# Cross-term gather moved to the SP queue in two DMAs, with the field classes reordered to S, E, D and the weight set-up rewritten to match

A Trainium2 kernel in raw Bass, reviewed for correctness before it was run.

## The reference

~~~python
import numpy as np
import jax
import jax.numpy as jnp
def _softmax(x, axis=-1):
    return jax.nn.softmax(x, axis=axis)
def _gelu(x):
    return jax.nn.gelu(x, approximate=True)
def _silu(x):
    return jax.nn.silu(x)
def _sigmoid(x):
    return jax.nn.sigmoid(x)
def _layernorm(x, axis=-1, eps=1e-05):
    m = jnp.mean(x, axis=axis, keepdims=True)
    v = jnp.var(x, axis=axis, keepdims=True)
    return (x - m) / jnp.sqrt(v + eps)
def _scatter_add(tgt, idx, src, axis=0):
    return tgt.at[idx].add(src)
def _segment_sum(src, seg, n):
    return jax.ops.segment_sum(src, seg, n)
kernel_name = 'mk_dlrm_tower_d1_rec_r8_b82193'
def setup_inputs(seed: int=0):
    np.random.seed(seed)
    _w = jnp.asarray
    def _rec_inputs():
        import jax
        import jax.numpy as jnp
        _tk = jax.random.key(seed)
        dense_ctx = jax.random.normal(jax.random.fold_in(_tk, 190), (2048, 16), jnp.float32)
        ids = jnp.stack([jax.random.randint(jax.random.fold_in(_tk, 200 + f), (2048,), 0, v, jnp.int32) for f, v in enumerate([1000, 1250, 12500, 125000, 12500, 1000, 1000, 1000, 12500, 125000, 12500, 1250, 1000, 1250, 12500, 1250, 125000, 12500, 1000, 12500, 125000, 12500, 125000, 12500, 12500, 1000])], axis=1)
        tbl_0 = 0.05 * jax.random.normal(jax.random.fold_in(_tk, 500 + 0), (1000, 32), jnp.float32)
        tbl_1 = 0.05 * jax.random.normal(jax.random.fold_in(_tk, 500 + 1), (1250, 32), jnp.float32)
        tbl_2 = 0.05 * jax.random.normal(jax.random.fold_in(_tk, 500 + 2), (12500, 32), jnp.float32)
        tbl_3 = 0.05 * jax.random.normal(jax.random.fold_in(_tk, 500 + 3), (125000, 32), jnp.float32)
        tbl_4 = 0.05 * jax.random.normal(jax.random.fold_in(_tk, 500 + 4), (12500, 32), jnp.float32)
        tbl_5 = 0.05 * jax.random.normal(jax.random.fold_in(_tk, 500 + 5), (1000, 32), jnp.float32)
        tbl_6 = 0.05 * jax.random.normal(jax.random.fold_in(_tk, 500 + 6), (1000, 32), jnp.float32)
        tbl_7 = 0.05 * jax.random.normal(jax.random.fold_in(_tk, 500 + 7), (1000, 32), jnp.float32)
        tbl_8 = 0.05 * jax.random.normal(jax.random.fold_in(_tk, 500 + 8), (12500, 32), jnp.float32)
        tbl_9 = 0.05 * jax.random.normal(jax.random.fold_in(_tk, 500 + 9), (125000, 32), jnp.float32)
        tbl_10 = 0.05 * jax.random.normal(jax.random.fold_in(_tk, 500 + 10), (12500, 32), jnp.float32)
        tbl_11 = 0.05 * jax.random.normal(jax.random.fold_in(_tk, 500 + 11), (1250, 32), jnp.float32)
        tbl_12 = 0.05 * jax.random.normal(jax.random.fold_in(_tk, 500 + 12), (1000, 32), jnp.float32)
        tbl_13 = 0.05 * jax.random.normal(jax.random.fold_in(_tk, 500 + 13), (1250, 32), jnp.float32)
        tbl_14 = 0.05 * jax.random.normal(jax.random.fold_in(_tk, 500 + 14), (12500, 32), jnp.float32)
        tbl_15 = 0.05 * jax.random.normal(jax.random.fold_in(_tk, 500 + 15), (1250, 32), jnp.float32)
        tbl_16 = 0.05 * jax.random.normal(jax.random.fold_in(_tk, 500 + 16), (125000, 32), jnp.float32)
        tbl_17 = 0.05 * jax.random.normal(jax.random.fold_in(_tk, 500 + 17), (12500, 32), jnp.float32)
        tbl_18 = 0.05 * jax.random.normal(jax.random.fold_in(_tk, 500 + 18), (1000, 32), jnp.float32)
        tbl_19 = 0.05 * jax.random.normal(jax.random.fold_in(_tk, 500 + 19), (12500, 32), jnp.float32)
        tbl_20 = 0.05 * jax.random.normal(jax.random.fold_in(_tk, 500 + 20), (125000, 32), jnp.float32)
        tbl_21 = 0.05 * jax.random.normal(jax.random.fold_in(_tk, 500 + 21), (12500, 32), jnp.float32)
        tbl_22 = 0.05 * jax.random.normal(jax.random.fold_in(_tk, 500 + 22), (125000, 32), jnp.float32)
        tbl_23 = 0.05 * jax.random.normal(jax.random.fold_in(_tk, 500 + 23), (12500, 32), jnp.float32)
        tbl_24 = 0.05 * jax.random.normal(jax.random.fold_in(_tk, 500 + 24), (12500, 32), jnp.float32)
        tbl_25 = 0.05 * jax.random.normal(jax.random.fold_in(_tk, 500 + 25), (1000, 32), jnp.float32)
        _rk = jax.random.fold_in(_tk, 7)
        W_top1 = 0.0606339 * jax.random.normal(jax.random.fold_in(_tk, 801), (272, 512), jnp.float32)
        W_top2 = 0.0441942 * jax.random.normal(jax.random.fold_in(_tk, 802), (512, 256), jnp.float32)
        W_top3 = 0.0625 * jax.random.normal(jax.random.fold_in(_tk, 803), (256, 1), jnp.float32)
        b_top1 = jnp.zeros((512,), jnp.float32)
        b_top2 = jnp.zeros((256,), jnp.float32)
        return (dense_ctx, ids, tbl_0, tbl_1, tbl_2, tbl_3, tbl_4, tbl_5, tbl_6, tbl_7, tbl_8, tbl_9, tbl_10, tbl_11, tbl_12, tbl_13, tbl_14, tbl_15, tbl_16, tbl_17, tbl_18, tbl_19, tbl_20, tbl_21, tbl_22, tbl_23, tbl_24, tbl_25, W_top1, b_top1, W_top2, b_top2, W_top3)
    dense_ctx, ids, tbl_0, tbl_1, tbl_2, tbl_3, tbl_4, tbl_5, tbl_6, tbl_7, tbl_8, tbl_9, tbl_10, tbl_11, tbl_12, tbl_13, tbl_14, tbl_15, tbl_16, tbl_17, tbl_18, tbl_19, tbl_20, tbl_21, tbl_22, tbl_23, tbl_24, tbl_25, W_top1, b_top1, W_top2, b_top2, W_top3 = _rec_inputs()
    def _L0_rec_setup():
        import jax, jax.numpy as jnp
        import numpy as np
        M_FIELDS = 26
        H1 = 128
        H2 = 128
        BATCH = 256
        EMB_K = 32
        def _cin_layer(x_prev, x0, W, b):
            return jnp.einsum('bik,bjk,hij->bhk', x_prev, x0, W) + b[None, :, None]
        key = jax.random.key(seed)
        k0, k1, k2, k3, k4 = jax.random.split(key, 5)
        inputs = jax.random.normal(k0, (BATCH, M_FIELDS, EMB_K), dtype=jnp.float32)
        W1 = jax.random.normal(k1, (H1, M_FIELDS, M_FIELDS), dtype=jnp.float32) * 0.05
        b1 = jax.random.normal(k2, (H1,), dtype=jnp.float32) * 0.05
        W2 = jax.random.normal(k3, (H2, H1, M_FIELDS), dtype=jnp.float32) * 0.05
        b2 = jax.random.normal(k4, (H2,), dtype=jnp.float32) * 0.05
        return {'inputs': inputs, 'W1': W1, 'b1': b1, 'W2': W2, 'b2': b2}
    _L0_rec_all = _L0_rec_setup()
    _L0_rec_in = {k: v for k, v in _L0_rec_all.items() if k in ('W1', 'b1', 'W2', 'b2')}
    del _L0_rec_all
    return {'dense_ctx': dense_ctx, 'ids': ids, 'tbl_0': tbl_0, 'tbl_1': tbl_1, 'tbl_2': tbl_2, 'tbl_3': tbl_3, 'tbl_4': tbl_4, 'tbl_5': tbl_5, 'tbl_6': tbl_6, 'tbl_7': tbl_7, 'tbl_8': tbl_8, 'tbl_9': tbl_9, 'tbl_10': tbl_10, 'tbl_11': tbl_11, 'tbl_12': tbl_12, 'tbl_13': tbl_13, 'tbl_14': tbl_14, 'tbl_15': tbl_15, 'tbl_16': tbl_16, 'tbl_17': tbl_17, 'tbl_18': tbl_18, 'tbl_19': tbl_19, 'tbl_20': tbl_20, 'tbl_21': tbl_21, 'tbl_22': tbl_22, 'tbl_23': tbl_23, 'tbl_24': tbl_24, 'tbl_25': tbl_25, 'W_top1': W_top1, 'b_top1': b_top1, 'W_top2': W_top2, 'b_top2': b_top2, 'W_top3': W_top3, 'L0_rec_W1': _L0_rec_in['W1'], 'L0_rec_b1': _L0_rec_in['b1'], 'L0_rec_W2': _L0_rec_in['W2'], 'L0_rec_b2': _L0_rec_in['b2']}
def reference(dense_ctx, ids, tbl_0, tbl_1, tbl_2, tbl_3, tbl_4, tbl_5, tbl_6, tbl_7, tbl_8, tbl_9, tbl_10, tbl_11, tbl_12, tbl_13, tbl_14, tbl_15, tbl_16, tbl_17, tbl_18, tbl_19, tbl_20, tbl_21, tbl_22, tbl_23, tbl_24, tbl_25, W_top1, b_top1, W_top2, b_top2, W_top3, L0_rec_W1, L0_rec_b1, L0_rec_W2, L0_rec_b2):
    import jax
    import jax.numpy as jnp
    def _L0_rec_ref(inputs, W1, b1, W2, b2):
        import jax, jax.numpy as jnp
        import numpy as np
        M_FIELDS = 26
        H1 = 128
        H2 = 128
        BATCH = 256
        EMB_K = 32
        def _cin_layer(x_prev, x0, W, b):
            return jnp.einsum('bik,bjk,hij->bhk', x_prev, x0, W) + b[None, :, None]
        x1 = _cin_layer(inputs, inputs, W1, b1)
        x2 = _cin_layer(x1, inputs, W2, b2)
        res = jnp.concatenate([x1, x2], axis=1)
        return jnp.sum(res, axis=-1)
    e = jnp.stack([tbl_0[ids[:, 0]], tbl_1[ids[:, 1]], tbl_2[ids[:, 2]], tbl_3[ids[:, 3]], tbl_4[ids[:, 4]], tbl_5[ids[:, 5]], tbl_6[ids[:, 6]], tbl_7[ids[:, 7]], tbl_8[ids[:, 8]], tbl_9[ids[:, 9]], tbl_10[ids[:, 10]], tbl_11[ids[:, 11]], tbl_12[ids[:, 12]], tbl_13[ids[:, 13]], tbl_14[ids[:, 14]], tbl_15[ids[:, 15]], tbl_16[ids[:, 16]], tbl_17[ids[:, 17]], tbl_18[ids[:, 18]], tbl_19[ids[:, 19]], tbl_20[ids[:, 20]], tbl_21[ids[:, 21]], tbl_22[ids[:, 22]], tbl_23[ids[:, 23]], tbl_24[ids[:, 24]], tbl_25[ids[:, 25]]], axis=1)
    z = _L0_rec_ref(e, L0_rec_W1, L0_rec_b1, L0_rec_W2, L0_rec_b2)
    z = z.reshape(z.shape[0], -1)
    h = jnp.concatenate([z, dense_ctx], axis=1)
    h = jnp.maximum(h @ W_top1 + b_top1, 0.0)
    h = jnp.maximum(h @ W_top2 + b_top2, 0.0)
    y = h @ W_top3
    return y
_drawn_inputs = setup_inputs
def setup_inputs(seed=0):
    import zlib
    import numpy as np
    out = dict(_drawn_inputs(seed))
    spreads = {'b_top1': (0.0, 2.0), 'b_top2': (0.0, 0.8)}
    factors = {'tbl_0': 8.0,
     'tbl_1': 8.0,
     'tbl_2': 8.0,
     'tbl_3': 8.0,
     'tbl_4': 8.0,
     'tbl_5': 8.0,
     'tbl_6': 8.0,
     'tbl_7': 8.0,
     'tbl_8': 8.0,
     'tbl_9': 8.0,
     'tbl_10': 8.0,
     'tbl_11': 8.0,
     'tbl_12': 8.0,
     'tbl_13': 8.0,
     'tbl_14': 8.0,
     'tbl_15': 8.0,
     'tbl_16': 8.0,
     'tbl_17': 8.0,
     'tbl_18': 8.0,
     'tbl_19': 8.0,
     'tbl_20': 8.0,
     'tbl_21': 7.665,
     'tbl_22': 8.0,
     'tbl_23': 8.0,
     'tbl_24': 8.0,
     'tbl_25': 8.0,
     'L0_rec_W1': 8.0,
     'L0_rec_W2': 4.12,
     'dense_ctx': 5.868}
    for name, (base, spread) in spreads.items():
        noise = np.random.default_rng([zlib.crc32(name.encode()), seed]).standard_normal(out[name].shape)
        drawn = base * np.exp(spread * noise) if base else spread * noise
        out[name] = jnp.asarray(drawn.astype(out[name].dtype))
    for name, factor in factors.items():
        out[name] = (out[name] * factor).astype(out[name].dtype)
    return out
~~~

## The kernel before

This version passed the check below.

~~~python
from contextlib import ExitStack
import concourse.bass as bass
from concourse import mybir
F32 = mybir.dt.float32
I32 = mybir.dt.int32
ALU = mybir.AluOpType
ACT = mybir.ActivationFunctionType
B = 2048
NF = 26
K = 32
H = 128
DN = 16
M1, M2 = 512, 256
NS, ND, NE = 11, 9, 6
S0, D0, E0 = 0, NS, NS + ND
NC = ND + NE
def tri(n):
    return n * (n + 1) // 2
SS0 = 0
DD0 = SS0 + tri(NS)
ONE0 = DD0 + tri(ND)
XD0 = ONE0 + 1
R0 = XD0 + ND
SE0 = 0
EE0 = SE0 + NS * NE
R1 = EE0 + tri(NE)
C0, C1 = NF + 1, NC + 1
NCOL = C0 + C1
RXS, RXE = NS * ND, NE * ND
ZXS, ZXE = NCOL, NCOL + 1
NT = NCOL + 2
P = 128
U = P // K
TILE = 128
G = TILE // U
HG = G // 2
QG = HG // 2
PAIR = 2 * TILE
NPAIR = B // PAIR
LAST = NPAIR - 1
BANK = 512
XS, XD = 0, NS + (NS - 1) // 2
XE = XD + ND + (ND - 1) // 2
SLOTS = XE + NE + (NE - 1) // 2
VS, VC = NS * NF, NC * NC
VB = VS + VC
VL = VB + 1
assert VL <= BANK
def cyclic_parts(n):
    for d in range(n // 2 + 1):
        last = n // 2 if 2 * d == n else n
        unwrapped = min(n - d, last)
        yield d * n, 0, d, unwrapped, d
        if last > unwrapped:
            yield d * n + unwrapped, unwrapped, 0, last - unwrapped, d
def view(tensor, p0, p1, offset, dims):
    base = tensor[p0:p1, offset:offset + 1]
    return bass.AP(base.tensor, base.offset, [list(base.ap[0])] + [list(d) for d in dims])
def build(nc, t):
    with ExitStack() as ctx:
        def sb(name, shape, dt=F32):
            return ctx.enter_context(nc.sbuf_tensor(name, shape, dt))
        def pb(name, n):
            return ctx.enter_context(nc.psum_tensor(name, [P, n * BANK], F32))
        def sem(name):
            return ctx.enter_context(nc.semaphore(name))
        region_a = sb("region_a", [P, max((NF + 1) * VL, NCOL * PAIR)])
        V = region_a
        W1S = NF * VL
        SUMS = 0
        NPROD = HG * 2 * P
        prod = sb("prod", [P, 2 * NPROD])
        PROD = [0, NPROD]
        w2_sb = prod[:, NPROD:NPROD + NF * H]
        W1_RAW = NPROD + NF * H
        NDIAG = HG * U * C0
        diag = sb("diag", [P, 2 * NDIAG])
        DIAG = [0, NDIAG]
        TOPW = 8 * PAIR
        region_b = sb("region_b", [P, max(NT * P, TOPW + 3 * M1 + 4 * M2)])
        WROW = region_b
        z_sb = region_b[:, 0:2 * PAIR]
        h1_sb = region_b[:, 2 * PAIR:6 * PAIR]
        h2_sb = region_b[:, 6 * PAIR:8 * PAIR]
        wt1 = region_b[:, TOPW:TOPW + 2 * M1]
        wt1d = region_b[0:DN, TOPW + 2 * M1:TOPW + 3 * M1]
        wt2 = region_b[:, TOPW + 3 * M1:TOPW + 3 * M1 + 4 * M2]
        weights = sb("weights", [P, NT * H])
        index = [sb(f"index{n}", [P, NF], I32) for n in range(2)]
        rows = [sb(f"rows{n}", [P, NF * K]) for n in range(2)]
        x = [sb(f"x{n}", [P, SLOTS * G]) for n in range(2)]
        wt3 = sb("wt3", [P, 2])
        bt1 = sb("bt1", [P, 4])
        bt2 = sb("bt2", [P, 2])
        b2 = sb("b2", [P, 1])
        b2k = sb("b2k", [P, 1])
        ident = sb("ident", [P, P])
        turn = sb("turn", [1, 2])
        cross_s = sb("cross_s", [RXS, PAIR])
        cross_e = sb("cross_e", [RXE, PAIR])
        side = sb("side", [64, B])
        YP = 32
        sum_ps = [pb(f"sum_ps{n}", 3) for n in range(2)]
        gen = [pb(f"gen{n}", 1) for n in range(2)]
        index_in = [sem(f"index_in{n}") for n in range(2)]
        gathered = [sem(f"gathered{n}") for n in range(2)]
        w1_in, w2_in, ident_in = sem("w1_in"), sem("w2_in"), sem("ident_in")
        small_in, top_in = sem("small_in"), sem("top_in")
        turns = sem("turns")
        ident0 = sem("ident0")
        w1_sum, w1_ready = sem("w1_sum"), sem("w1_ready")
        v_summed, v_saved = sem("v_summed"), sem("v_saved")
        wrow_first, wrow_ready = sem("wrow_first"), sem("wrow_ready")
        w_turned, w_saved = sem("w_turned"), sem("w_saved")
        diag_zero, diag_set = sem("diag_zero"), sem("diag_set")
        x_ready = sem("x_ready")
        prod_ready = sem("prod_ready")
        diag_ready = sem("diag_ready")
        summed = sem("summed")
        sums_saved = sem("sums_saved")
        sums0_saved = sem("sums0_saved")
        cross_in = sem("cross_in")
        z_summed, z_saved = sem("z_summed"), sem("z_saved")
        h1_summed, h1_saved = sem("h1_summed"), sem("h1_saved")
        h2_summed, h2_saved = sem("h2_summed"), sem("h2_saved")
        y_summed, y_saved, y_out = sem("y_summed"), sem("y_saved"), sem("y_out")
        GATHERED = 16 * NF
        CROSS_IN = 16 * (NS + NE)
        SMALL_IN = 16 * 5
        TOP_IN = 16 * 3
        NTURN = -(-NT // 4)
        block = ctx.enter_context(nc.Block())
        @block.sync
        def _(sp):
            for n in range(2):
                sp.dma_start(index[n][:, :], t["ids"][n * TILE:(n + 1) * TILE, :]).then_inc(index_in[n], 16)
            sp.dma_start(prod[:, W1_RAW:W1_RAW + NF * NF], t["L0_rec_W1"].rearrange("h i j -> h (i j)")).then_inc(w1_in, 16)
            sp.dma_start(region_a[:, W1S + VB:W1S + VB + 1], t["L0_rec_b1"]).then_inc(w1_in, 16)
            sp.dma_start(w2_sb, t["L0_rec_W2"].rearrange("i l h -> i (l h)")).then_inc(w2_in, 16)
            sp.dma_start(wt3[:, :], t["W_top3"]).then_inc(small_in, 16)
            sp.dma_start(bt1[:, :], t["b_top1"]).then_inc(small_in, 16)
            sp.dma_start(bt2[:, :], t["b_top2"]).then_inc(small_in, 16)
            sp.dma_start(b2[:, :], t["L0_rec_b2"]).then_inc(small_in, 16)
            sp.dma_start(side[0:DN, :], t["dense_ctx"]).then_inc(small_in, 16)
            with sp.Fori(1, NPAIR) as j:
                for n in range(2):
                    sp.wait_ge(gathered[n], GATHERED * j)
                    sp.dma_start(index[n][:, :], t["ids"][bass.ds(j * PAIR + n * TILE, TILE), :]).then_inc(index_in[n], 16)
            sp.wait_ge(y_saved, NPAIR + 1)
            sp.dma_start(t["out"], side[YP:YP + 1, :]).then_inc(y_out, 16)
            sp.wait_ge(y_out, 16)
        @block.gpsimd
        def _(pool):
            def gather(j, n, first):
                pool.wait_ge(index_in[n], 16 * (j + 1))
                if not first:
                    pool.wait_ge(x_ready, 2 * j + n - 1)
                    pool.wait_ge(turns, 2 * j + n - 1)
                    nc.gpsimd.tensor_tensor(turn[:, 1:2], turn[:, 0:1], turn[:, 0:1], ALU.add).then_inc(turns, 1)
                for f in range(NF):
                    pool.indirect_dma_start(
                        out=rows[n][:, f * K:(f + 1) * K], out_offset=None, in_=t[f"tbl_{f}"],
                        in_offset=bass.IndirectOffsetOnAxis(ap=index[n][:, f:f + 1], axis=0),
                    ).then_inc(gathered[n], 16)
            gather(0, 0, True)
            nc.gpsimd.memset(turn[:, :], 0.0).then_inc(turns, 1)
            nc.gpsimd.memset(ident[:, :], 0.0).then_inc(ident0, 1)
            pool.wait_ge(ident0, 1)
            nc.gpsimd.affine_select(out=ident[:, :], in_=ident[:, :], compare_op=ALU.not_equal, fill=1.0, base=0,
                                    pattern=[[-1, P]], channel_multiplier=1).then_inc(ident_in, 1)
            gather(0, 1, True)
            with pool.Fori(1, NPAIR) as j:
                for n in range(2):
                    gather(j, n, False)
        @block.vector
        def _(dve):
            add, copy = nc.vector.tensor_tensor, nc.vector.tensor_copy
            nc.vector.memset(diag[:, :], 0.0).then_inc(diag_zero, 1)
            nc.vector.memset(WROW[:, C0 * P:NT * P], 0.0)
            nc.vector.memset(view(WROW, 0, P, ONE0, [[P, C0], [1, P - ONE0]]), 0.0)
            dve.wait_ge(w1_in, 32)
            add(view(V, 0, P, W1S, [[NF, NS], [1, NF]]), view(prod, 0, P, W1_RAW, [[NF, NS], [1, NF]]),
                view(prod, 0, P, W1_RAW, [[1, NS], [NF, NF]]), ALU.add)
            corner = W1_RAW + NS * NF + NS
            add(view(V, 0, P, W1S + VS, [[NC, NC], [1, NC]]), view(prod, 0, P, corner, [[NF, NC], [1, NC]]),
                view(prod, 0, P, corner, [[1, NC], [NF, NC]]), ALU.add).then_inc(w1_sum, 1)
            dve.wait_ge(w1_sum, 1)
            for first, step, n in ((W1S, NF + 1, NS), (W1S + VS, NC + 1, NC)):
                on_diagonal = view(V, 0, P, first, [[step, n]])
                last = nc.vector.tensor_scalar(on_diagonal, on_diagonal, 0.5, None, ALU.mult)
            last.then_inc(w1_ready, 1)
            dve.wait_ge(w1_ready, 1)
            for u in range(U):
                for n in range(2):
                    last = nc.vector.memset(view(diag, u * K, (u + 1) * K, DIAG[n] + u * C0 + NF, [[U * C0, HG]]), 1.0)
            last.then_inc(diag_set, 1)
            nc.vector.memset(view(prod, 0, P, PROD[0] + ONE0, [[2 * P, HG]]), 1.0)
            def v(l, i, j, dims):
                if i >= NS > j:
                    i, j, dims = j, i, [(a, c, b, n) for a, b, c, n in dims]
                start, width = (i * NF + j, NF) if i < NS else (VS + (i - NS) * NC + j - NS, NC)
                return view(V, 0, P, l * VL + start, [[a * VL + b * width + c, n] for a, b, c, n in dims])
            def w(col, row, dims):
                return view(WROW, 0, P, col * P + row, [[a * P + b, n] for a, b, n in dims])
            def columns(lo, hi, first_col, row0, n, f0, symmetric=False):
                for r, i, j, count, d in cyclic_parts(n):
                    out = w(first_col, row0 + r, [(1, 0, hi - lo), (0, 1, count)])
                    direct = v(lo, f0 + i, f0 + j, [(1, 0, 0, hi - lo), (0, 1, 1, count)])
                    if symmetric:
                        add(out, direct, v(f0 + j, f0 + i, lo, [(0, 0, 1, hi - lo), (1, 1, 0, count)]), ALU.add)
                    else:
                        copy(out, direct)
            def columns_rest(lo, hi, first_col, row0, n, f0):
                for r, i, j, count, d in cyclic_parts(n):
                    if d:
                        out = w(first_col, row0 + r, [(1, 0, hi - lo), (0, 1, count)])
                        add(out, out, v(f0 + i, f0 + j, lo, [(0, 0, 1, hi - lo), (1, 1, 0, count)]), ALU.add)
            columns(NF, NF + 1, NF, SS0, NS, S0)
            columns(NF, NF + 1, NF, DD0, ND, D0)
            copy(w(ZXS, 0, [(0, ND, NS), (0, 1, ND)]), v(NF, S0, D0, [(0, 1, 0, NS), (0, 0, 1, ND)]))
            copy(w(ZXE, 0, [(0, ND, NE), (0, 1, ND)]), v(NF, E0, D0, [(0, 1, 0, NE), (0, 0, 1, ND)]))
            dve.wait_ge(v_saved, NS)
            columns(S0, D0, S0, SS0, NS, S0)
            dve.wait_ge(v_saved, NS + ND)
            columns(D0, E0, D0, DD0, ND, D0)
            columns(S0, D0, S0, DD0, ND, D0, True)
            def finish_weights():
                dve.wait_ge(v_saved, NF)
                dve.wait_ge(small_in, SMALL_IN)
                columns(D0, NF, D0, SS0, NS, S0, True)
                columns(E0, NF, E0, DD0, ND, D0, True)
                copy(w(0, ONE0, [(1, 0, C0)]), view(V, 0, P, VB, [[VL, C0]]))
                add(w(C0, SE0, [(1, 0, ND), (0, NS, NE), (0, 1, NS)]),
                    v(D0, S0, E0, [(1, 0, 0, ND), (0, 0, 1, NE), (0, 1, 0, NS)]),
                    v(E0, S0, D0, [(0, 0, 1, ND), (1, 0, 0, NE), (0, 1, 0, NS)]), ALU.add)
                copy(w(C0 + ND, SE0, [(1, 0, NE + 1), (0, NS, NE), (0, 1, NS)]),
                     v(E0, S0, E0, [(1, 0, 0, NE + 1), (0, 0, 1, NE), (0, 1, 0, NS)]))
                columns(D0, E0, C0, EE0, NE, E0, True)
                columns(E0, NF, C0 + ND, EE0, NE, E0)
                columns(NF, NF + 1, C0 + NC, EE0, NE, E0)
                nc.vector.tensor_scalar(b2k[:, :], b2[:, :], float(K), None, ALU.mult).then_inc(wrow_first, 1)
                dve.wait_ge(wrow_first, 1)
                columns_rest(D0, NF, D0, SS0, NS, S0)
                columns_rest(S0, D0, S0, DD0, ND, D0)
                columns_rest(E0, NF, E0, DD0, ND, D0)
                columns_rest(D0, E0, C0, EE0, NE, E0)
                for e in range(NE):
                    out = w(C0 + ND + e, SE0 + e * NS, [(1, 0, NE - e), (0, 1, NS)])
                    add(out, out, v(S0, E0 + e, E0 + e, [(0, 0, 1, NE - e), (1, 0, 0, NS)]), ALU.add)
                out = w(C0, SE0, [(1, 0, ND), (0, NS, NE), (0, 1, NS)])
                add(out, out, v(S0, E0, D0, [(0, 0, 1, ND), (0, 1, 0, NE), (1, 0, 0, NS)]), ALU.add).then_inc(wrow_ready, 1)
            mul = nc.vector.tensor_tensor
            def products(n, h):
                xt, at = x[n], h * HG
                def p(row, dims):
                    return view(prod, 0, P, PROD[h] + row, dims + [[2 * P, HG]])
                def xs(slot, dims):
                    return view(xt, 0, P, slot * G + at, dims + [[1, HG]])
                for first_row, slot, m in ((SS0, XS, NS), (DD0, XD, ND), (P + EE0, XE, NE)):
                    shifts = (m + 1) // 2
                    mul(p(first_row, [[m, shifts], [1, m]]), xs(slot, [[0, shifts], [G, m]]),
                        xs(slot, [[G, shifts], [G, m]]), ALU.mult)
                    if m % 2 == 0:
                        mul(p(first_row + m * shifts, [[1, m // 2]]), xs(slot, [[G, m // 2]]),
                            xs(slot + m // 2, [[G, m // 2]]), ALU.mult)
                mul(p(P + SE0, [[NS, NE], [1, NS]]), xs(XE, [[G, NE], [0, NS]]), xs(XS, [[0, NE], [G, NS]]), ALU.mult)
                copy(p(XD0, [[1, ND]]), xs(XD, [[G, ND]])).then_inc(prod_ready, 1)
            def transposes(j, n):
                dve.wait_ge(gathered[n], GATHERED * (j + 1))
                for slot, f, m in ((XS, S0, NS), (XS + NS, S0, (NS - 1) // 2), (XD, D0, ND), (XD + ND, D0, (ND - 1) // 2),
                                   (XE, E0, NE), (XE + NE, E0, (NE - 1) // 2)):
                    last = nc.vector.transpose(x[n][:, slot * G:(slot + m) * G], rows[n][:, f * K:(f + m) * K])
                last.then_inc(x_ready, 1)
                dve.wait_ge(x_ready, 2 * j + n + 1)
            def tile(j, n):
                dve.wait_ge(diag_ready, 4 * j + 2 * n - 2)
                transposes(j, n)
                for h in range(2):
                    dve.wait_ge(summed, 8 * j + 4 * n + 2 * h - 2)
                    products(n, h)
            transposes(0, 0)
            products(0, 0)
            finish_weights()
            dve.wait_ge(v_summed, NF)
            nc.vector.memset(view(prod, 0, P, PROD[1] + ONE0, [[2 * P, HG]]), 1.0)
            products(0, 1)
            transposes(0, 1)
            for h in range(2):
                dve.wait_ge(summed, 2 * h + 2)
                products(1, h)
            with dve.Fori(1, NPAIR) as j:
                for n in range(2):
                    tile(j, n)
        @block.scalar
        def _(act):
            for l in range(NF):
                act.wait_ge(v_summed, l + 1)
                nc.scalar.copy(region_a[:, l * VL:(l + 1) * VL], sum_ps[l % 2][:, 0:VL]).then_inc(v_saved, 1)
            def diagonal(n, h):
                for u in range(U):
                    for slot, a, m in ((XS, S0, NS), (XD, D0, ND), (XE, E0, NE)):
                        last = nc.scalar.copy(
                            view(diag, u * K, (u + 1) * K, DIAG[h] + u * C0 + a, [[1, m], [U * C0, HG]]),
                            view(x[n], u * K, (u + 1) * K, slot * G + h * HG, [[G, m], [1, HG]]))
                last.then_inc(diag_ready, 1)
            def save_sums(n, q):
                ps, at = sum_ps[q % 2], SUMS + n * TILE + q * QG * U
                nc.scalar.copy(view(region_a, 0, R0, at, [[PAIR, C0], [QG // 2 * U, 2], [1, QG // 2 * U]]),
                               view(ps, 0, R0, 0, [[1, C0], [BANK, 2], [C0, QG // 2 * U]])).then_inc(sums0_saved, 1)
                nc.scalar.copy(view(region_a, 0, R1, at + C0 * PAIR, [[PAIR, C1], [1, QG * U]]),
                               view(ps, 0, R1, 2 * BANK, [[1, C1], [C1, QG * U]])).then_inc(sums_saved, 1)
            def save_z(p, n=PAIR):
                act.wait_ge(z_summed, 2 * p + 2)
                for i in range(2):
                    nc.scalar.activation(z_sb[:, i * PAIR:i * PAIR + n], gen[0][:, i * PAIR:i * PAIR + n],
                                         ACT.Identity, bias=b2k[:, :] if i else 0.0).then_inc(z_saved, 1)
            def save_h1(p, n=PAIR):
                for m in range(4):
                    if m % 2 == 0:
                        act.wait_ge(h1_summed, 4 * p + m + 2)
                    nc.scalar.activation(h1_sb[:, m * PAIR:m * PAIR + n], gen[1 - m // 2][:, m % 2 * PAIR:m % 2 * PAIR + n],
                                         ACT.Relu, bias=bt1[:, m:m + 1]).then_inc(h1_saved, 1)
            def save_h2(p, n=PAIR):
                act.wait_ge(h2_summed, 2 * p + 2)
                for m in range(2):
                    nc.scalar.activation(h2_sb[:, m * PAIR:m * PAIR + n], gen[1][:, m * PAIR:m * PAIR + n], ACT.Relu,
                                         bias=bt2[:, m:m + 1]).then_inc(h2_saved, 1)
            def save_y(p, at, n=PAIR):
                act.wait_ge(y_summed, p + 1)
                nc.scalar.copy(side[YP:YP + 1, bass.ds(at, n)], gen[1][0:1, 0:n]).then_inc(y_saved, 1)
            def lay_cross(quarters, at=0, n=PAIR):
                act.wait_ge(sums0_saved, quarters)
                for f0, m, cross in ((S0, NS, cross_s), (E0, NE, cross_e)):
                    for f in range(m):
                        c = (f0 + f) * PAIR + at
                        act.dma_start(cross[f * ND:(f + 1) * ND, at:at + n],
                                      region_a[XD0:R0, c:c + n]).then_inc(cross_in, 16)
            def pair(j, first=False):
                for n in range(2):
                    for q in range(4):
                        act.wait_ge(summed, 8 * j + 4 * n + q + 1)
                        save_sums(n, q)
                        if not first and (n, q) == (0, 1):
                            save_h1(j - 1)
                        if not first and (n, q) == (0, 3):
                            save_h2(j - 1)
                        if q % 2 and not n:
                            if q == 1:
                                act.wait_ge(x_ready, 2 * j + 2)
                            diagonal(1, q // 2)
                lay_cross(8 * j + 8)
                act.wait_ge(x_ready, 2 * j + 3)
                for h in range(2):
                    diagonal(0, h)
                if not first:
                    save_y(j - 1, (j - 1) * PAIR)
                save_z(j)
            def last_pair():
                for q in range(4):
                    act.wait_ge(summed, 8 * LAST + q + 1)
                    save_sums(0, q)
                    if q == 1:
                        save_h1(LAST - 1)
                lay_cross(8 * LAST + 4, 0, TILE)
                save_h2(LAST - 1)
                save_y(LAST - 1, (LAST - 1) * PAIR)
                save_z(LAST, TILE)
                act.wait_ge(x_ready, 2 * NPAIR)
                for h in range(2):
                    diagonal(1, h)
                save_h1(LAST, TILE)
                for q in range(4):
                    act.wait_ge(summed, 8 * LAST + q + 5)
                    save_sums(1, q)
                    if q == 1:
                        save_h2(LAST, TILE)
                lay_cross(8 * NPAIR, TILE, TILE)
                save_y(LAST, LAST * PAIR, TILE)
                save_z(NPAIR, TILE)
                save_h1(NPAIR, TILE)
                save_h2(NPAIR, TILE)
                save_y(NPAIR, LAST * PAIR + TILE, TILE)
            act.wait_ge(diag_set, 1)
            act.wait_ge(x_ready, 1)
            for h in range(2):
                diagonal(0, h)
            for q in range(NTURN):
                m = min(4, NT - 4 * q)
                act.wait_ge(w_turned, q + 1)
                nc.scalar.copy(weights[:, 4 * q * H:(4 * q + m) * H], gen[q % 2][:, 0:m * H]).then_inc(w_saved, 1)
            act.dma_start(wt1, t["W_top1"][0:2 * H, :].rearrange("(c p) n -> p c n", p=P)).then_inc(top_in, 16)
            act.dma_start(wt1d, t["W_top1"][2 * H:2 * H + DN, :]).then_inc(top_in, 16)
            act.dma_start(wt2, t["W_top2"].rearrange("(c p) n -> p c n", p=P)).then_inc(top_in, 16)
            pair(0, first=True)
            with act.Fori(1, LAST) as j:
                pair(j)
            last_pair()
        @block.tensor
        def _(pe):
            pe.wait_ge(w2_in, 16)
            pe.wait_ge(w1_ready, 1)
            for l in range(NF):
                if l >= 2:
                    pe.wait_ge(v_saved, l - 1)
                nc.tensor.matmul(sum_ps[l % 2][:, 0:VL], w2_sb[:, l * H:(l + 1) * H], region_a[:, W1S:W1S + VL],
                                 start=True, stop=True).then_inc(v_summed, 1)
            def turn_weights():
                pe.wait_ge(ident_in, 1)
                pe.wait_ge(wrow_ready, 1)
                for q in range(NTURN):
                    if q >= 2:
                        pe.wait_ge(w_saved, q - 1)
                    for c in range(4 * q, min(4 * q + 4, NT)):
                        last = nc.tensor.transpose(gen[q % 2][:, c % 4 * H:(c % 4 + 1) * H], WROW[:, c * P:(c + 1) * P], ident[:, :])
                    last.then_inc(w_turned, 1)
            def sums(n, h, q):
                ps = sum_ps[q % 2]
                for g in range(QG):
                    gh = (q % 2) * QG + g
                    p, d = PROD[h] + gh * 2 * P, DIAG[h] + gh * U * C0
                    o = (g // (QG // 2)) * BANK + g % (QG // 2) * U * C0
                    nc.tensor.matmul(ps[0:R0, o:o + U * C0], prod[:, p:p + R0], diag[:, d:d + U * C0], start=True, stop=True)
                    o = 2 * BANK + g * U * C1
                    last = nc.tensor.matmul(ps[0:R1, o:o + U * C1], prod[:, p + P:p + P + R1],
                                            view(diag, 0, P, d + D0, [[C0, U], [1, C1]]), start=True, stop=True)
                last.then_inc(summed, 1)
            def weight(block_rows, c):
                return weights[0:block_rows, c * H:(c + 1) * H]
            def saved(block_rows, c, at, n):
                return view(region_a, 0, block_rows, SUMS + c * PAIR + at, [[1, n]])
            def h1(p, at, n=PAIR):
                pe.wait_ge(z_saved, 2 * p + 2)
                for m in range(4):
                    out = gen[1 - m // 2][:, m % 2 * PAIR:m % 2 * PAIR + n]
                    for c in range(2):
                        nc.tensor.matmul(out, wt1[:, c * M1 + m * P:c * M1 + (m + 1) * P], z_sb[:, c * PAIR:c * PAIR + n],
                                         start=c == 0, stop=False)
                    nc.tensor.matmul(out, wt1d[:, m * P:(m + 1) * P], side[0:DN, bass.ds(at, n)],
                                     start=False, stop=True).then_inc(h1_summed, 1)
            def h2(p, n=PAIR):
                pe.wait_ge(h1_saved, 4 * p + 4)
                for m in range(2):
                    for c in range(4):
                        last = nc.tensor.matmul(gen[1][:, m * PAIR:m * PAIR + n], wt2[:, c * M2 + m * P:c * M2 + (m + 1) * P],
                                                h1_sb[:, c * PAIR:c * PAIR + n], start=c == 0, stop=c == 3)
                    last.then_inc(h2_summed, 1)
            def y(p, n=PAIR):
                pe.wait_ge(h2_saved, 2 * p + 2)
                for c in range(2):
                    last = nc.tensor.matmul(gen[1][0:1, 0:n], wt3[:, c:c + 1], h2_sb[:, c * PAIR:c * PAIR + n],
                                            start=c == 0, stop=c == 1)
                last.then_inc(y_summed, 1)
            def quarter(j, n, q):
                if q % 2 == 0:
                    pe.wait_ge(prod_ready, 4 * j + 2 * n + q // 2 + 1)
                    pe.wait_ge(diag_ready, 4 * j + 2 * n + q // 2 + 1)
                sums(n, q // 2, q)
            def z(p, quarters, at=0, n=PAIR):
                z1, z2 = gen[0][:, 0:n], gen[0][:, PAIR:PAIR + n]
                pe.wait_ge(sums0_saved, quarters)
                for a in range(NF):
                    nc.tensor.matmul(z2, weight(R0, a), saved(R0, a, at, n), start=a == 0, stop=False)
                pe.wait_ge(sums_saved, quarters)
                for a in range(NC):
                    last = nc.tensor.matmul(z2, weight(R1, C0 + a), saved(R1, C0 + a, at, n), start=False, stop=a == NC - 1)
                last.then_inc(z_summed, 1)
                nc.tensor.matmul(z1, weight(R0, NF), saved(R0, NF, at, n), start=True, stop=False)
                nc.tensor.matmul(z1, weight(R1, C0 + NC), saved(R1, C0 + NC, at, n), start=False, stop=False)
                pe.wait_ge(cross_in, CROSS_IN * (p + 1))
                nc.tensor.matmul(z1, weight(RXS, ZXS), cross_s[:, at:at + n], start=False, stop=False)
                nc.tensor.matmul(z1, weight(RXE, ZXE), cross_e[:, at:at + n], start=False, stop=True).then_inc(z_summed, 1)
            def pair(j):
                for n in range(2):
                    for q in range(4):
                        pe.wait_ge(sums_saved, 8 * j + 4 * n + q - 1)
                        quarter(j, n, q)
                        if (n, q) == (0, 1):
                            h1(j - 1, (j - 1) * PAIR)
                        if (n, q) == (0, 3):
                            h2(j - 1)
                y(j - 1)
                z(j, 8 * j + 8)
            def last_pair():
                for n in range(2):
                    if n:
                        h1(LAST, LAST * PAIR, TILE)
                    for q in range(4):
                        pe.wait_ge(sums_saved, 8 * LAST + 4 * n + q - 1)
                        quarter(LAST, n, q)
                        if (n, q) == (0, 1):
                            h1(LAST - 1, (LAST - 1) * PAIR)
                        if (n, q) == (1, 1):
                            h2(LAST, TILE)
                    if n:
                        y(LAST, TILE)
                        z(NPAIR, 8 * NPAIR, TILE, TILE)
                    else:
                        h2(LAST - 1)
                        y(LAST - 1)
                        z(LAST, 8 * LAST + 4, 0, TILE)
                h1(NPAIR, LAST * PAIR + TILE, TILE)
                h2(NPAIR, TILE)
                y(NPAIR, TILE)
            for n in range(2):
                for q in range(4):
                    if n or q >= 2:
                        pe.wait_ge(sums_saved, 4 * n + q - 1)
                    else:
                        pe.wait_ge(v_saved, NF - 1 + q)
                    quarter(0, n, q)
                    if (n, q) == (0, 1):
                        turn_weights()
            pe.wait_ge(w_saved, NTURN)
            z(0, 8)
            pe.wait_ge(top_in, TOP_IN)
            pe.wait_ge(small_in, SMALL_IN)
            with pe.Fori(1, LAST) as j:
                pair(j)
            last_pair()
def kernel(**inputs):
    import numpy as np
    import concourse.bacc as bacc
    from concourse.bass_utils import run_bass_kernel_spmd
    nc = bacc.Bacc("TRN2", target_bir_lowering=False, num_devices=1)
    a = {name: np.asarray(v) for name, v in inputs.items()}
    a["L0_rec_W2"] = a["L0_rec_W2"].transpose(1, 2, 0)
    a["dense_ctx"] = a["dense_ctx"].reshape(B // TILE, U, G, DN).transpose(3, 0, 2, 1).reshape(DN, B)
    a["b_top1"] = a["b_top1"].reshape(M1 // P, P).T
    a["b_top2"] = a["b_top2"].reshape(M2 // P, P).T
    a["W_top3"] = a["W_top3"].reshape(M2 // P, P).T
    a["L0_rec_b1"] = a["L0_rec_b1"].reshape(H, 1)
    a["L0_rec_b2"] = a["L0_rec_b2"].reshape(H, 1)
    arrays, t = {}, {}
    for name, v in a.items():
        arrays[name] = np.ascontiguousarray(v)
        t[name] = nc.dram_tensor(name, v.shape, mybir.dt.from_np(v.dtype), kind="ExternalInput").ap()
    t["out"] = nc.dram_tensor("out", (1, B), F32, kind="ExternalOutput").ap()
    build(nc, t)
    r = run_bass_kernel_spmd(nc, [arrays], core_ids=[0])
    y = r.results[0]["out"]
    return y.reshape(B // TILE, G, U).transpose(0, 2, 1).reshape(B, 1)
~~~

## The change

The 17 small copies that ACT issued per pair to lay out the S×D and E×D sums become two SBUF-to-SBUF DMAs on the SP queue, which frees the Scalar engine's instruction stream. To make that possible the E fields now come directly after the S fields. The 17 fields that are crossed with D are then columns 0 to 16 of the saved sums, and one source pattern `[[PAIR, NX], [1, n]]` reads them all. Each cross tile holds rows ordered (d, field), seven D fields in the first and two in the second. The Vector engine's weight assembly follows the new field order and merges calls whose column ranges have become adjacent.

~~~diff
--- before.py
+++ after.py
@@ -4,16 +4,18 @@
 F32 = mybir.dt.float32
 I32 = mybir.dt.int32
 ALU = mybir.AluOpType
 ACT = mybir.ActivationFunctionType
+P = 128
 B = 2048
 NF = 26
 K = 32
 H = 128
 DN = 16
 M1, M2 = 512, 256
 NS, ND, NE = 11, 9, 6
-S0, D0, E0 = 0, NS, NS + ND
+S0, E0, D0 = 0, NS, NS + NE
+NX = NS + NE
 NC = ND + NE
 def tri(n):
     return n * (n + 1) // 2
 SS0 = 0
@@ -25,12 +27,12 @@
 EE0 = SE0 + NS * NE
 R1 = EE0 + tri(NE)
 C0, C1 = NF + 1, NC + 1
 NCOL = C0 + C1
-RXS, RXE = NS * ND, NE * ND
-ZXS, ZXE = NCOL, NCOL + 1
+XA = P // NX
+CROSS = ((0, XA), (XA, ND))
+ZX = NCOL
 NT = NCOL + 2
-P = 128
 U = P // K
 TILE = 128
 G = TILE // U
 HG = G // 2
@@ -95,10 +97,9 @@
         b2 = sb("b2", [P, 1])
         b2k = sb("b2k", [P, 1])
         ident = sb("ident", [P, P])
         turn = sb("turn", [1, 2])
-        cross_s = sb("cross_s", [RXS, PAIR])
-        cross_e = sb("cross_e", [RXE, PAIR])
+        cross = [sb(f"cross{i}", [(hi - lo) * NX, PAIR]) for i, (lo, hi) in enumerate(CROSS)]
         side = sb("side", [64, B])
         YP = 32
         sum_ps = [pb(f"sum_ps{n}", 3) for n in range(2)]
         gen = [pb(f"gen{n}", 1) for n in range(2)]
@@ -124,9 +125,9 @@
         h1_summed, h1_saved = sem("h1_summed"), sem("h1_saved")
         h2_summed, h2_saved = sem("h2_summed"), sem("h2_saved")
         y_summed, y_saved, y_out = sem("y_summed"), sem("y_saved"), sem("y_out")
         GATHERED = 16 * NF
-        CROSS_IN = 16 * (NS + NE)
+        CROSS_IN = 16 * len(CROSS)
         SMALL_IN = 16 * 5
         TOP_IN = 16 * 3
         NTURN = -(-NT // 4)
         block = ctx.enter_context(nc.Block())
@@ -141,12 +142,20 @@
             sp.dma_start(bt1[:, :], t["b_top1"]).then_inc(small_in, 16)
             sp.dma_start(bt2[:, :], t["b_top2"]).then_inc(small_in, 16)
             sp.dma_start(b2[:, :], t["L0_rec_b2"]).then_inc(small_in, 16)
             sp.dma_start(side[0:DN, :], t["dense_ctx"]).then_inc(small_in, 16)
+            def lay_cross(quarters, at=0, n=PAIR):
+                sp.wait_ge(sums0_saved, quarters)
+                for tile, (lo, hi) in zip(cross, CROSS):
+                    sp.dma_start(tile[:, at:at + n],
+                                 view(region_a, XD0 + lo, XD0 + hi, SUMS + at, [[PAIR, NX], [1, n]])).then_inc(cross_in, 16)
             with sp.Fori(1, NPAIR) as j:
                 for n in range(2):
                     sp.wait_ge(gathered[n], GATHERED * j)
                     sp.dma_start(index[n][:, :], t["ids"][bass.ds(j * PAIR + n * TILE, TILE), :]).then_inc(index_in[n], 16)
+                lay_cross(8 * j)
+            lay_cross(8 * LAST + 4, 0, TILE)
+            lay_cross(8 * NPAIR, TILE, TILE)
             sp.wait_ge(y_saved, NPAIR + 1)
             sp.dma_start(t["out"], side[YP:YP + 1, :]).then_inc(y_out, 16)
             sp.wait_ge(y_out, 16)
         @block.gpsimd
@@ -216,39 +225,40 @@
                         out = w(first_col, row0 + r, [(1, 0, hi - lo), (0, 1, count)])
                         add(out, out, v(f0 + i, f0 + j, lo, [(0, 0, 1, hi - lo), (1, 1, 0, count)]), ALU.add)
             columns(NF, NF + 1, NF, SS0, NS, S0)
             columns(NF, NF + 1, NF, DD0, ND, D0)
-            copy(w(ZXS, 0, [(0, ND, NS), (0, 1, ND)]), v(NF, S0, D0, [(0, 1, 0, NS), (0, 0, 1, ND)]))
-            copy(w(ZXE, 0, [(0, ND, NE), (0, 1, ND)]), v(NF, E0, D0, [(0, 1, 0, NE), (0, 0, 1, ND)]))
+            for i, (lo, hi) in enumerate(CROSS):
+                for f0, m in ((S0, NS), (E0, NE)):
+                    copy(w(ZX + i, f0, [(0, NX, hi - lo), (0, 1, m)]), v(NF, D0 + lo, f0, [(0, 1, 0, hi - lo), (0, 0, 1, m)]))
             dve.wait_ge(v_saved, NS)
-            columns(S0, D0, S0, SS0, NS, S0)
-            dve.wait_ge(v_saved, NS + ND)
-            columns(D0, E0, D0, DD0, ND, D0)
-            columns(S0, D0, S0, DD0, ND, D0, True)
+            columns(S0, E0, S0, SS0, NS, S0)
+            dve.wait_ge(v_saved, NX)
+            columns(E0, D0, E0, SS0, NS, S0, True)
             def finish_weights():
                 dve.wait_ge(v_saved, NF)
                 dve.wait_ge(small_in, SMALL_IN)
                 columns(D0, NF, D0, SS0, NS, S0, True)
-                columns(E0, NF, E0, DD0, ND, D0, True)
+                columns(D0, NF, D0, DD0, ND, D0)
+                columns(S0, D0, S0, DD0, ND, D0, True)
                 copy(w(0, ONE0, [(1, 0, C0)]), view(V, 0, P, VB, [[VL, C0]]))
-                add(w(C0, SE0, [(1, 0, ND), (0, NS, NE), (0, 1, NS)]),
+                add(w(C0 + NE, SE0, [(1, 0, ND), (0, NS, NE), (0, 1, NS)]),
                     v(D0, S0, E0, [(1, 0, 0, ND), (0, 0, 1, NE), (0, 1, 0, NS)]),
                     v(E0, S0, D0, [(0, 0, 1, ND), (1, 0, 0, NE), (0, 1, 0, NS)]), ALU.add)
-                copy(w(C0 + ND, SE0, [(1, 0, NE + 1), (0, NS, NE), (0, 1, NS)]),
-                     v(E0, S0, E0, [(1, 0, 0, NE + 1), (0, 0, 1, NE), (0, 1, 0, NS)]))
-                columns(D0, E0, C0, EE0, NE, E0, True)
-                columns(E0, NF, C0 + ND, EE0, NE, E0)
+                for lo, m, col in ((E0, NE, C0), (NF, 1, C0 + NC)):
+                    copy(w(col, SE0, [(1, 0, m), (0, NS, NE), (0, 1, NS)]),
+                         v(lo, S0, E0, [(1, 0, 0, m), (0, 0, 1, NE), (0, 1, 0, NS)]))
+                columns(D0, NF, C0 + NE, EE0, NE, E0, True)
+                columns(E0, D0, C0, EE0, NE, E0)
                 columns(NF, NF + 1, C0 + NC, EE0, NE, E0)
                 nc.vector.tensor_scalar(b2k[:, :], b2[:, :], float(K), None, ALU.mult).then_inc(wrow_first, 1)
                 dve.wait_ge(wrow_first, 1)
-                columns_rest(D0, NF, D0, SS0, NS, S0)
+                columns_rest(E0, NF, E0, SS0, NS, S0)
                 columns_rest(S0, D0, S0, DD0, ND, D0)
-                columns_rest(E0, NF, E0, DD0, ND, D0)
-                columns_rest(D0, E0, C0, EE0, NE, E0)
+                columns_rest(D0, NF, C0 + NE, EE0, NE, E0)
                 for e in range(NE):
-                    out = w(C0 + ND + e, SE0 + e * NS, [(1, 0, NE - e), (0, 1, NS)])
+                    out = w(C0 + e, SE0 + e * NS, [(1, 0, NE - e), (0, 1, NS)])
                     add(out, out, v(S0, E0 + e, E0 + e, [(0, 0, 1, NE - e), (1, 0, 0, NS)]), ALU.add)
-                out = w(C0, SE0, [(1, 0, ND), (0, NS, NE), (0, 1, NS)])
+                out = w(C0 + NE, SE0, [(1, 0, ND), (0, NS, NE), (0, 1, NS)])
                 add(out, out, v(S0, E0, D0, [(0, 0, 1, ND), (0, 1, 0, NE), (1, 0, 0, NS)]), ALU.add).then_inc(wrow_ready, 1)
             mul = nc.vector.tensor_tensor
             def products(n, h):
                 xt, at = x[n], h * HG
@@ -327,15 +337,8 @@
                                          bias=bt2[:, m:m + 1]).then_inc(h2_saved, 1)
             def save_y(p, at, n=PAIR):
                 act.wait_ge(y_summed, p + 1)
                 nc.scalar.copy(side[YP:YP + 1, bass.ds(at, n)], gen[1][0:1, 0:n]).then_inc(y_saved, 1)
-            def lay_cross(quarters, at=0, n=PAIR):
-                act.wait_ge(sums0_saved, quarters)
-                for f0, m, cross in ((S0, NS, cross_s), (E0, NE, cross_e)):
-                    for f in range(m):
-                        c = (f0 + f) * PAIR + at
-                        act.dma_start(cross[f * ND:(f + 1) * ND, at:at + n],
-                                      region_a[XD0:R0, c:c + n]).then_inc(cross_in, 16)
             def pair(j, first=False):
                 for n in range(2):
                     for q in range(4):
                         act.wait_ge(summed, 8 * j + 4 * n + q + 1)
@@ -347,9 +350,8 @@
                         if q % 2 and not n:
                             if q == 1:
                                 act.wait_ge(x_ready, 2 * j + 2)
                             diagonal(1, q // 2)
-                lay_cross(8 * j + 8)
                 act.wait_ge(x_ready, 2 * j + 3)
                 for h in range(2):
                     diagonal(0, h)
                 if not first:
@@ -360,9 +362,8 @@
                     act.wait_ge(summed, 8 * LAST + q + 1)
                     save_sums(0, q)
                     if q == 1:
                         save_h1(LAST - 1)
-                lay_cross(8 * LAST + 4, 0, TILE)
                 save_h2(LAST - 1)
                 save_y(LAST - 1, (LAST - 1) * PAIR)
                 save_z(LAST, TILE)
                 act.wait_ge(x_ready, 2 * NPAIR)
@@ -373,9 +374,8 @@
                     act.wait_ge(summed, 8 * LAST + q + 5)
                     save_sums(1, q)
                     if q == 1:
                         save_h2(LAST, TILE)
-                lay_cross(8 * NPAIR, TILE, TILE)
                 save_y(LAST, LAST * PAIR, TILE)
                 save_z(NPAIR, TILE)
                 save_h1(NPAIR, TILE)
                 save_h2(NPAIR, TILE)
@@ -421,9 +421,9 @@
                     o = (g // (QG // 2)) * BANK + g % (QG // 2) * U * C0
                     nc.tensor.matmul(ps[0:R0, o:o + U * C0], prod[:, p:p + R0], diag[:, d:d + U * C0], start=True, stop=True)
                     o = 2 * BANK + g * U * C1
                     last = nc.tensor.matmul(ps[0:R1, o:o + U * C1], prod[:, p + P:p + P + R1],
-                                            view(diag, 0, P, d + D0, [[C0, U], [1, C1]]), start=True, stop=True)
+                                            view(diag, 0, P, d + NS, [[C0, U], [1, C1]]), start=True, stop=True)
                 last.then_inc(summed, 1)
             def weight(block_rows, c):
                 return weights[0:block_rows, c * H:(c + 1) * H]
             def saved(block_rows, c, at, n):
@@ -466,10 +466,12 @@
                 last.then_inc(z_summed, 1)
                 nc.tensor.matmul(z1, weight(R0, NF), saved(R0, NF, at, n), start=True, stop=False)
                 nc.tensor.matmul(z1, weight(R1, C0 + NC), saved(R1, C0 + NC, at, n), start=False, stop=False)
                 pe.wait_ge(cross_in, CROSS_IN * (p + 1))
-                nc.tensor.matmul(z1, weight(RXS, ZXS), cross_s[:, at:at + n], start=False, stop=False)
-                nc.tensor.matmul(z1, weight(RXE, ZXE), cross_e[:, at:at + n], start=False, stop=True).then_inc(z_summed, 1)
+                for i, (lo, hi) in enumerate(CROSS):
+                    last = nc.tensor.matmul(z1, weight((hi - lo) * NX, ZX + i), cross[i][:, at:at + n],
+                                            start=False, stop=i == len(CROSS) - 1)
+                last.then_inc(z_summed, 1)
             def pair(j):
                 for n in range(2):
                     for q in range(4):
                         pe.wait_ge(sums_saved, 8 * j + 4 * n + q - 1)
~~~

## The check

The check is the build for the chip, then a run in the instruction-level simulator with its race detector on. The run must end, and the outputs must be finite and agree with the reference within bounds. The ways it can end:

A. it passes
B. a data race: two accesses to the same memory (SBUF, PSUM or DRAM) that nothing orders, a PSUM bank conflict among them
C. a semaphore race: a wait that different increments can meet, or an increment or clear that is not ordered with a wait and can change what the wait sees
D. deadlock or hang: instructions wait on each other for ever, whether the build finds the cycle, the simulator stops, or the run times out
E. NaN or inf turns up in an output or on the way
F. wrong values: finite, but they differ from the reference by more than the check allows
G. a read of memory that was never written or still holds another tile's data, or an access out of bounds
H. the build refuses the kernel: no space, an operand or instruction that the hardware rules do not allow, or a check of the builder such as low-precision accumulation
I. the chip stops the program with an error

## The review, before the run

**Field order against V's layout (least trusted).** Each V row has two blocks. The first is 11 rows of width `NF` for first field < `NS`. The second starts at `VS` = 286 and is a 15×15 corner of width `NC` for fields 11 to 25. `v()` picks the block and the swap from the starting indices only, so one view must not step its row field across `NS`.

Before, `D0 == NS`, so `columns(S0, D0, S0, DD0, ND, D0, True)` covered the S fields only, and E had its own call. Now `D0` = 17, so the same text covers fields 0 to 16.

- The direct operand steps only `l`, so it is right.
- The symmetric operand is `v(f0 + j, f0 + i, lo, [(0, 0, 1, hi - lo), ...])` with `lo = 0`. The test `i >= NS > j` holds and the indices swap. Start becomes `D0 + i`, and the 17 fields step by `NF` = 26.
- For field 11, i = 0 this reads offset 11·26 + 17 = 303, which is corner offset 17: row 1, column 2, the coefficient of fields (12, 13). The right offset is 286 + 6 = 292, fields (11, 17).
- For field 13 it reads corner offset 69, fields (15, 20), where offset 36, fields (13, 17), is needed.
- `columns_rest(S0, D0, S0, DD0, ND, D0)` makes the same step.

The largest address is 16·26 + 25 = 441, below `VL` = 512 and written, so nothing is out of bounds, unwritten or NaN. The result is finite wrong coefficients for every E·D·D monomial's `V[d](e, d')` parts. That is 2·6·81 = 972 of 17576 ordered triples. With terms of similar size this gives an error of roughly a third of z2's rms, far past rounding.

**Other views.**
- `columns_rest(E0, NF, E0, SS0, ...)` has its row field in S and steps columns by 1 inside the first block: safe.
- EE rows with D columns and the SE adds with D columns stay in one block: safe.
- The ZX copies are split at S/E, so each stays in one block. Row `(d-lo)*17 + field` matches the DMA order: safe.
- Block 1's `d + NS` with `C1` = 16 covers columns 11 to 26. `C0 + e`, `C0 + NE + d` and `C0 + NC` agree with it.

**Semaphores.** `cross_in` gains 32 per `lay_cross`. There are seven calls in the loop and two after it, nine in all. `z` runs for p = 0 to 8 and waits for 32·(p+1). `sums0_saved` reaches 64, and SP waits for 8 to 56, then 60, then 64.

**Reuse of the cross tiles.** The next write waits on `sums0_saved` beyond z(p). ACT reaches those saves only after `save_z`, which waits for `z_summed` from the last cross matmul. Ordered.

**Reuse of region_a.** The next pair's `save_sums` follows `save_z(j)`. That follows z1, which waited for `cross_in`. The DMA has finished reading by then. The two last half tiles are disjoint.

**Deadlock.** SP loads index j before it blocks in `lay_cross(8 * j)`. ACT's wait on `x_ready` 2j+3 needs index j+1, which SP issues after `lay_cross(8j)`. Pair j−1 is already saved by then. No cycle.

**V and WROW timing.** The waits 11, 17 and 26 on `v_saved` cover the `l` values used after each. The adds in place come after `wrow_first`. V is not overwritten by sums until `w_turned`, which follows `wrow_ready`.

**DMA shapes.** The source is [7, 17, n] and the destination [119, n]; the second pair is [2, 17, n] and [34, n]. Element counts match. `wt1` already pairs a 2-D tile with a 3-D source, though there the leading dims agree. Partitions come from dim 0 on both sides. A small build risk remains.

**Space.** Cross tiles cost the same bytes per partition. Matmul depths 119 and 34 fit.

Chances: A 3%, B 1%, C 1%, D 1%, E 1%, F 87%, G 1%, H 5%, I 0%.

Forecast: F.

## The result

The version gave wrong values.

~~~text
output 0 (2048, 1): relative error 4.228e-01 (under 2e-2 is asked for); farthest at (1588, 0): -3.499987840652466 for 17.536514282226562
~~~

## The repair

A later version passed the same check. Against the failing version:

~~~diff
--- before.py
+++ after.py
@@ -238,7 +238,8 @@
                 dve.wait_ge(small_in, SMALL_IN)
                 columns(D0, NF, D0, SS0, NS, S0, True)
                 columns(D0, NF, D0, DD0, ND, D0)
-                columns(S0, D0, S0, DD0, ND, D0, True)
+                columns(S0, E0, S0, DD0, ND, D0, True)
+                columns(E0, D0, E0, DD0, ND, D0, True)
                 copy(w(0, ONE0, [(1, 0, C0)]), view(V, 0, P, VB, [[VL, C0]]))
                 add(w(C0 + NE, SE0, [(1, 0, ND), (0, NS, NE), (0, 1, NS)]),
                     v(D0, S0, E0, [(1, 0, 0, ND), (0, 0, 1, NE), (0, 1, 0, NS)]),
@@ -252,7 +253,8 @@
                 nc.vector.tensor_scalar(b2k[:, :], b2[:, :], float(K), None, ALU.mult).then_inc(wrow_first, 1)
                 dve.wait_ge(wrow_first, 1)
                 columns_rest(E0, NF, E0, SS0, NS, S0)
-                columns_rest(S0, D0, S0, DD0, ND, D0)
+                columns_rest(S0, E0, S0, DD0, ND, D0)
+                columns_rest(E0, D0, E0, DD0, ND, D0)
                 columns_rest(D0, NF, C0 + NE, EE0, NE, E0)
                 for e in range(NE):
                     out = w(C0 + e, SE0 + e * NS, [(1, 0, NE - e), (0, 1, NS)])
~~~

## Which parts matter

Each of these was run through the same check:

- only the part of the repair at lines 241 to 241 (from `columns(S0, D0, S0, DD0, ND, D0, True)`) of the failing version: gave wrong values ("output 0 (2048, 1): relative error 2.462e-01 (under 2e-2 is asked for); farthest at (1816, 0): 10.222973823547363 for -6.395048141479492")
- only the part of the repair at lines 255 to 255 (from `columns_rest(S0, D0, S0, DD0, ND, D0)`) of the failing version: gave wrong values ("output 0 (2048, 1): relative error 3.453e-01 (under 2e-2 is asked for); farthest at (1588, 0): 2.021636962890625 for 17.536514282226562")

## Why

The fault is in two lines of the Vector engine's weight assembly: `columns(S0, D0, S0, DD0, ND, D0, True)` and `columns_rest(S0, D0, S0, DD0, ND, D0)`. The change to the field constants gave them a new meaning.

Before, `D0` was `NS` = 11, so `S0` to `D0` meant fields 0 to 10. E had its own calls, `columns(E0, NF, E0, DD0, ND, D0, True)` and the matching `columns_rest`. After the change `E0` = 11 and `D0` = 17, so the same range covers S and E together. The separate E calls are gone.

The two classes are stored differently. A pair whose first field is below `NS` sits at `i * NF + j`, in rows of 26. A pair with both fields at or above `NS` sits in a 15×15 corner that begins at `VS` = 286. `v()` chooses the block once, from the starting indices, and its strides then hold for the whole view.

In the symmetric operand `v(f0 + j, f0 + i, lo, [(0, 0, 1, hi - lo), (1, 1, 0, count)])`, `lo` is 0 and `f0 + i` is at least 17. The test `i >= NS > j` holds, the indices swap, and the 17 fields step by `NF` = 26 in the first block.

Fields 0 to 10 are right. With i = 0, field 11 reads 11·26 + 17 = 303, which is corner offset 17, row 1, column 2: the pair (12, 13). The pair wanted, (11, 17), is at 286 + 6 = 292. Fields 12 to 16 also land on wrong corner entries. The operand of `columns_rest` swaps and steps in the same way.

The highest address is 16·26 + 25 = 441, inside the 511 pair columns of a V row. Every read is of written, finite data, so the check reports only values: relative error 4.228e-01 against 2e-2. The wrong weights are E columns on D·D rows and enter only z2. z1 uses column `NF`, column `C0 + NC` and the ZX columns, which these two calls do not write.

The repair splits each call at `E0`. The first half keeps fields 0 to 10. The second half has `lo` = 11, so `i >= NS > j` is false, there is no swap, and the view starts in the corner and steps by 1. The corner was made symmetric during set-up, so this gives the wanted pair. The repair corrects the coefficients themselves.

The runs of parts show that both splits are needed:

- With only line 241 replaced, the error is 2.462e-01. What remains is `columns_rest`, which adds to 36 rows.
- With only line 255 replaced, it is 3.453e-01. What remains is the symmetric add, which covers 45 rows, the nine squares among them. It is the larger share, as the row counts suggest.
- The root of the sum of the two squares is about 0.424, close to the 4.228e-01 of the whole. This fits two separate faults, though the layers after z are not linear.

The repair leaves alone the SP queue's `lay_cross`, the two cross tiles, the `cross_in` counts, the ZX columns, the `d + NS` diagonal start and the other calls of the weight assembly. The repaired version passes with them as they are.

The evidence does not show z2 or single weights. The path from the wrong coefficients to the particular output at (1588, 0) is reasoned from the code, not measured.

## On a chip

The same wrong coefficients should be formed on a chip, with nothing reported: the views are legal, each element stays inside its V row, and they name the wrong elements. This rests on the code and on the page "SBUF — State Buffer" of the Trainium skill, which says that every dim after the first is an element step along the same partition. No chip run is shown.

## The review in hindsight

The review named the cause and the right letter. The deciding step was to state what `v()` requires, that "one view must not step its row field across `NS`", and then to test each merged call against it with the new constants. The two calls that failed kept their text while `D0` moved from 11 to 17.

It worked the addresses out (303 against 292) and bounded the largest at 441. That closed the out-of-bounds and NaN outcomes and left only wrong values. It also found `columns_rest` as a second place, which the runs of parts confirm is a separate fault.

Its "roughly a third of z2's rms" is an error at z2, while the tool measures the output after three more layers. The two figures should not be compared directly, but either is far above the bound. The small build risk it kept for the three-dimensional DMA source did not come about: the repaired version passes with those DMAs unchanged.

## What to carry to other kernels

When index constants are reordered, check again every call that uses them as a range, above all the calls whose text did not change, because the range may now take in another class. If a helper picks a storage block and stride from the first index, no view built from it may step across the block's edge; put the first index past the edge through the formula and compare the address with the one wanted. The same mistake can stand in sibling helpers: here each of the two calls was split, and repairing either alone still failed.
